# A change to a kernel

A Trainium2 kernel in raw Bass. Each change is traced through the code before it is run; then its result is given, and at the end why.

## The inputs

From the reference program:

~~~python
kernel_name = 'mk_adaln_attn_ffn_d1_seqx_r4_8f3e18'
~~~

The reference program's inputs, by name, type and shape:

~~~text
x: float32 [2, 1024, 256]
itok_Sx32_0_1023: int32 [1024, 32]
condB_uprev: float32 [2]
condB_tauraws: float32 [2]
cond_256: float32 [2, 64]
condB_bn2: float32 [2]
cond_1024: float32 [2, 256]
mask_SxS_bk0: bool [1024, 1024]
mask_Sx32_bk1: bool [1024, 32]
L0_cond_Wq: float32 [256, 256]
L0_cond_bq: float32 [256]
L0_cond_Wk: float32 [256, 256]
L0_cond_bk: float32 [256]
L0_cond_Wv: float32 [256, 256]
L0_cond_bv: float32 [256]
L0_cond_Wo: float32 [256, 256]
L0_cond_bo: float32 [256]
L0_attn_W_kqv: float32 [768, 256]
L0_attn_b_kqv: float32 [768]
L0_attn_W_proj: float32 [256, 256]
L0_attn_b_proj: float32 [256]
L0_cond2_tau_ctx: float32 []
L0_cond2_Wg: float32 [256, 512]
L0_cond2_bg: float32 [256]
L0_cond2_Wn1: float32 [64, 256]
L0_cond2_bn1: float32 [64]
L0_cond2_Wsoma: float32 [256, 256]
L0_cond2_bsoma: float32 [256]
L0_cond2_Wtemp: float32 [256, 256]
L0_cond2_btemp: float32 [256]
L0_cond2_Wout: float32 [256, 256]
L0_cond2_gamma: float32 [256]
L0_cond2_beta: float32 [256]
L0_ffn_router_w: float32 [8, 256]
L0_ffn_rg: float32 [8, 256, 1024]
L0_ffn_ru: float32 [8, 256, 1024]
L0_ffn_rd: float32 [8, 1024, 256]
L0_ffn_sg: float32 [256, 2048]
L0_ffn_su: float32 [256, 2048]
L0_ffn_sd: float32 [2048, 256]
~~~

## The kernel

This version passes the check below. Parts that the changes do not touch are left out, as marked.

~~~python
from contextlib import ExitStack
import concourse.bass as bass
from concourse import mybir
ALU = mybir.AluOpType
ACT = mybir.ActivationFunctionType
AX = mybir.AxisListType
F32 = mybir.dt.float32
BF16 = mybir.dt.bfloat16
F16 = mybir.dt.float16
U8 = mybir.dt.uint8
I32 = mybir.dt.int32
U32 = mybir.dt.uint32
P = 128
B, S, D, H = 2, 1024, 256, 16
DH = D // H
T = B * S
DC = D // P
NT = S // P
HALF = 512
NH = S // HALF
QUAD = 4
NQ = H // QUAD
HB = P // QUAD
K_SPARSE = 32
LAMBDA_MAX, ALPHA, SPARSE_THRESHOLD = 10.0, 5.0, 1.0
SCALE = 1.0 / DH ** 0.5
SPANS = P // K_SPARSE
SPAN = S // SPANS
GROUP = 32
GROUPS = SPAN // GROUP
N_PROB = 6
PARTS = 3
Q_PART = [0, 1, 2, 0, 1, 0]
K_PART = [0, 1, 0, 1, 0, 2]
ROWS = DH * len(Q_PART)
ROWS_M = ROWS + PARTS
NEG = -1e30
HUGE = 1e30
HN = D // 4
ND = 2
E, TOPK = 8, 2
I_R, I_S = 4 * D, 8 * D
CAP = max(int(1.25 * T / E), 1)
SLOTS = E * CAP
ZEROED = 5
TILES = 3
ROOM = TILES * P
PAIRS_OF = QUAD // 2
LEAD = 0.6
FIN_STEPS = 6
FIN_AT = (0, 1, 1, 3, 3, 5, 6, 7)
STACK_LOADS, LATER = 7, 4
EARLY_PRODUCTS = (4, 0)
DEN_FIRST = (8, 12)
PAUSE = ("pause",)
GAP = [PAUSE] * 8
POOL_UNITS = (0, 1, 3, 4, 5, 7)
PV_LAG = 4
SPLIT_FIRST, SPLIT_AT = (1, 1, 1), (1, 4, 5)
SETS_FIRST, SETS = 4, 2
TURNS = [*range(0, NT, 2), *range(1, NT, 2)]
HOTS, ROW_BUFS = 3, 4
BANKED = ("product", "v", "max", "turn", "y", "resid", "listed")
BANKS = 3
MIXED = ("n1", "mod", "gate", "soma", "temp", "tok", "hT")
STEPS_PER_COLUMN = 2
WEIGHT_KINDS = ("wabs", "wsum", "wsplit")
MIX_KINDS = (*MIXED, "mixprep", "ctx", "gated", "mul", "scan", "blend", "temporal", "inner", "stat", "ln", "hnorm", "square", "rms", "inv", "resid")
STAT_LAG = 3
BLOCKS, EARLY = 4, 2
BLOCK_AT = (1, 3, 0, 2)
RAW_AT = (0, 2)
EXPONENT = 0x7F800000
TOP = 2.0 ** 14
PAIRED = ((0, 0), (0, 1), (1, 0))
EARLY_AT = {0: (0.12, 0.2, 0.3, 0.4), 1: (0.42, 0.62, 0.72, 0.82)}
COLUMNS_S, COLUMNS_R = I_S // P, I_R // P
CHUNKS = T // HALF
TPC = HALF // P
FAR = 1e5
LN_EPS = 1e-5
RMS_EPS = 1.1920928955078125e-07
CF = dict(ident=(0, P), sel_num=(P, 2 * P), sel_den=(3 * P, 2 * P), iota_e=(5 * P, E), slot_e=(5 * P + E, E))
CF_W = 5 * P + 2 * E
CB = dict(ident=(0, P), neg_qk=(P, P), neg_kq=(2 * P, P), before=(3 * P, P), ones=(4 * P, P), iota=(5 * P, P))
CB_W = 6 * P
CB_AT = dict(ident=0, neg_qk=HALF, before=HALF + P, ones=HALF + 2 * P, iota=HALF + 3 * P)
JOBS = [(att, b, q) for att, b in ((0, 0), (0, 1), (1, 0), (1, 1)) for q in range(NQ)]
class Signal:
    def __init__(self, handle, keys, step=1):
        self.handle, self.step = handle, step
        self.value = {k: (i + 1) * step for i, k in enumerate(keys)}
        self.total = len(self.value) * step
    def after(self, key):
        return self.handle, self.value[key]
    @property
    def end(self):
        return self.handle, self.total
class Psum:
    def __init__(self, tiles, full, empty, keys):
        self.tiles, self.full, self.empty = tiles, full, empty
        n = len(tiles)
        self.turn = {k: (i % n, i // n) for i, k in enumerate(keys)}
    def tile(self, key):
        return self.tiles[self.turn[key][0]]
    def filled(self, key):
        i, n = self.turn[key]
        return self.full[i], n + 1
    def emptied(self, key):
        i, n = self.turn[key]
        return self.empty[i], n + 1
    def vacant(self, key):
        i, n = self.turn[key]
        return self.empty[i], n
    def full_sem(self, key):
        return self.full[self.turn[key][0]]
    def empty_sem(self, key):
        return self.empty[self.turn[key][0]]
class Waits:
    def __init__(self, engine):
        self.engine, self.known = engine, {}
    def wait_ge(self, mark):
        handle, value = mark
        if value > self.known.get(id(handle), 0):
            self.known[id(handle)] = value
            self.engine.wait_ge(handle, value)
def to_pool(n, u):
    return JOBS[n][0] == 0 and u % 8 in POOL_UNITS
def place(n, u):
    if JOBS[n][0]:
        half, v = (0, u) if u < NT else (1, u - NT)
    else:
        half, v = divmod(u, PAIRS_OF * NT)
    return half, *divmod(v, PAIRS_OF)
def units_of(n):
    return 3 * NT if JOBS[n][0] else PAIRS_OF * NH * NT
def unit_at(n, half, kt, pair):
    return (half * NT if JOBS[n][0] else half * PAIRS_OF * NT) + kt * PAIRS_OF + pair
def first_of(n, half, kt):
    return max(kt * P - half * HALF, 0) if JOBS[n][0] else 0
def last_kt(n, half):
    return TPC * (half + 1) - 1 if JOBS[n][0] else NT - 1
def on_diagonal(n, half, kt):
    return JOBS[n][0] == 1 and kt >= half * TPC
def projection(att, b):
    return [("product", att, b, qk, mc, h) for qk in range(2) for mc in range(DC) for h in range(NH)]
def with_splits(plan, at):
    out, due = [], []
    for u in plan:
        out.append(u)
        if u[0] in BANKED:
            due = [(wait - 1, part) for wait, part in due]
            out += [part for wait, part in due if wait == 0]
            due = [(wait, part) for wait, part in due if wait]
        if u[0] == "product":
            due += [(wait, (part, *u[1:])) for wait, part in zip(at, ("second", "middle", "third"))]
    return out + [part for _, part in sorted(due, key=lambda z: z[0])]
def maxima(n):
    causal = JOBS[n][0] == 1
    return [("max", n, h, qt, half) for h in range(QUAD) for qt in range(NT) for half in range(NH)
            if not causal or half * HALF < (qt + 1) * P]
def max_width(u):
    _, n, _, qt, half = u
    return min((half + 1) * HALF, (qt + 1) * P if JOBS[n][0] else S) - half * HALF
def finish(n):
    return [("fin", n, k) for k in range(FIN_STEPS)]
def mix_stages(b):
    def products(name, *key):
        return [(name, b, *key, h) for h in range(NH)]
    gates = [("ctx", b, 0), products("n1"), ("ctx", b, 1), PAUSE]
    gates.append([u for d in range(ND) for u in products("mod", d)] + products("gate", 0))
# ... lines 172 to 177 left out
    traces += [("inner", b, mc) for mc in range(DC)]
    tokens, tiles = [], range(b * NT, (b + 1) * NT)
    for t in range(b * NT, (b + 1) * NT + STAT_LAG):
        tokens += [("tok", b, t)] if t in tiles else []
        tokens += [("stat", b, t - STAT_LAG)] if t - STAT_LAG in tiles else []
    tokens += [("ln", b), PAUSE, PAUSE] + [("hnorm", b, g) for g in range(NT // TPC)] + [PAUSE] * 3
    tokens += [("hT", b, g, c) for g in range(NT // TPC) for c in range(DC)]
    return gates, traces, tokens + [("square", b), PAUSE, PAUSE, PAUSE, ("rms", b)]
def flat(units):
    return [v for u in units for v in (u if isinstance(u, list) else [u]) if v != PAUSE]
def mix_plan(b):
    plan = []
    for u in [u for stage in mix_stages(b) for u in stage if u != PAUSE]:
        if u[0] in ("scan", "temporal", "stat") and plan[-1][0] in ("mul", "blend", "tok"):
            plan[-1] = [plan[-1], u]
        else:
            plan.append(u)
    return plan
STAGES = {0: lambda: [("mixprep",)] + mix_stages(0)[0], 1: lambda: mix_stages(0)[1], 2: lambda: mix_stages(0)[2]}
def halves(chains, n=4):
    return [[z for u in part for z in (u, PAUSE, PAUSE)] for part in (chains[:n], chains[n:])]
def spread(items, lo, hi, cost):
    total = sum(cost(u) for u in items)
    at, out = 0.0, []
    for u in items:
        out.append((lo + (hi - lo) * at / total, u))
        at += cost(u)
    return out
def cut(items, share, cost):
    total, at, k = sum(cost(u) for u in items), 0.0, 0
    while k < len(items) and at + cost(items[k]) / 2 < share * total:
        at += cost(items[k])
        k += 1
    return items[:k], items[k:]
def max_cost(u):
    return 120 + max_width(u) if u[0] == "max" else 0 if u[0].endswith("load") else 900
def with_tables(steps):
    out = []
    for t in range(NT):
        out.append(("kb", 1, t))
        if t + 2 < NT:
            out.append(("kb_load", 1, t + 2))
        out += [u for u in steps if u[3] == t]
    return out
def max_stream(n):
    def of_job(m):
        if m >= len(JOBS):
            return []
        return with_tables(maxima(m)) if JOBS[m] == (0, 1, 0) else maxima(m)
    mine, after = of_job(n + 1), of_job(n + 2)
    if n:
        mine = cut(mine, 1 - LEAD, max_cost)[1]
    after = cut(after, 1 - LEAD, max_cost)[0]
    out = spread(mine, 0, LEAD, max_cost) if mine else []
    if n + 1 < len(JOBS):
        steps = finish(n + 1) + [None] + [("turn", n + 1)]
        out += [(LEAD + FIN_AT[k] / units_of(n), u) for k, u in enumerate(steps) if u]
    return out + (spread(after, LEAD, 1, max_cost) if after else [])
def first_plan():
    products = sorted(projection(0, 0), key=lambda u: u[4])
    n = len(products) // 2
    plan = products[:n]
    for g in range(GROUPS):
        plan += [("count", g)] + products[n + g:n + g + 1]
    plan = with_splits(plan, SPLIT_FIRST)
    stored = plan.index(("third", *products[n - 1][1:]))
    plan = plan[:stored + 1] + [("stack", 0)] + plan[stored + 1:] + [("lam",)]
    rows = [(0, t, half) for half in range(NH) for t in range(NT)]
    tables = [[("kw", *k), ("kw_sum", *k)] + [("kw_load", *z) for z in rows[i + 2:i + 3]] for i, k in enumerate(rows)]
    for t in range(NT):
        tables[NT - 2 + t].append(("count_store", t))
    for h in range(NH):
        tables[-2 - h].append(("x1", h))
    plan += [("kw_load", *k) for k in rows[:2]]
    steps = maxima(0)
    for k, t in enumerate(TURNS):
        plan += [("turn_count", t), ("kb", 0, t)] + [u for u in steps if u[2:4] == (0, t)]
        if k >= 2:
            plan += tables.pop(0)
    for k, u in enumerate([u for u in steps if u[2]]):
        plan.append(u)
        if k % 4 == 0 and tables:
# ... lines 260 to 263 left out
def outputs(att, b):
    return [("y" if att == 0 else "resid", b, mc, half) for mc in range(DC) for half in range(NH)]
def behind_job(n):
    att, b, q = JOBS[n]
    loads, units = [], []
    if n == 1:
        loads += [("late_loads",), ("kb_load", 1, 0), ("kb_load", 1, 1)]
# ... lines 271 to 277 left out
    if q % 2 and n + 1 < len(JOBS):
        gap, later = (stage[:len(stage) // 2], stage[len(stage) // 2:]) if stage else (GAP, GAP)
        loads.insert(0, ("num", att, b, q // 2))
        units += [PAUSE] * (LATER if (att, q) == (1, 1) else 0) + gap + [("inv", att, b, q // 2)] + later + [("times", att, b, q // 2)]
    else:
        units += stage
    if q == NQ - 1 and n + 1 < len(JOBS):
        units += GAP + outputs(att, b)
    return loads, units
def weight_units(name, k):
    zs = range(1 if name == "r" else 2)
    return [("wabs", name, k, z) for z in zs], [("wsum", name, k)], [("wsplit", name, k, z) for z in zs]
def early_weights(opened):
    out = [(opened + 0.03 * j, 2, j, units) for j, units in enumerate(weight_units("r", 0))]
    for k, at in EARLY_AT.items():
        for j, units in enumerate([[("ffnload", k)], *weight_units("s", k)]):
            out.append((opened + (1 - opened) * at[j], 3 + k, j, units))
    return out
def attention_plan():
    plan = []
    extras, more = halves(projection(0, 1))
    late, behind, begun = [], [], -1
    queue = [(n, u) for n in range(len(JOBS)) for u in range(units_of(n))]
    for i in range(len(queue) + PV_LAG):
# ... lines 302 to 305 left out
        if n != begun:
# ... lines 307 to 311 left out
            ends = [sum(cost[:k + 1]) / sum(cost) for k in range(last)]
            opened = ends[PV_LAG] if n else 0
            loads = [("stack", n + 2)] if n + 2 < len(JOBS) else []
            if n:
                front, units = behind_job(n - 1)
                loads += front
                extras += units
                if JOBS[n - 1][0] == 0 and JOBS[n - 1][2] == NQ - 1:
                    one, more = halves(projection(1, JOBS[n - 1][1]), EARLY_PRODUCTS[JOBS[n - 1][1]])
                    extras += one
            steps = [(opened + (0.9 - opened) * k / len(extras), 0, k, f) for k, f in enumerate(extras)]
            steps += [(at, 1, k, f) for k, (at, f) in enumerate(max_stream(n))]
            if n == len(JOBS) - 1:
                steps += early_weights(opened)
            steps = [(at, f) for at, _, _, f in sorted(steps)]
            extras, more = more, []
        if u == (PV_LAG + 1 if n else 0):
# ... lines 329 to 332 left out
        now = []
        while steps and (u >= last - 1 or steps[0][0] < ends[u]):
            now.append(steps.pop(0)[1])
        plan += flat(now[:1])
        if i < len(queue):
            plan.append(("score", n, u))
        if 0 < i <= len(queue):
            m, v = queue[i - 1]
            if JOBS[m][0] == 0 and not to_pool(m, v):
                plan.append(("weigh", m, v))
        plan += flat(now[1:])
        if i >= PV_LAG:
            m, v = queue[i - PV_LAG]
# ... lines 346 to 355 left out
    plan.append(("o", len(JOBS) - 1, 1))
    return first_plan() + with_splits(flat(plan), SPLIT_AT)
def route_plan(b):
    return [("logit", b), ("soft", b), ("pick", b)] + [PAUSE] * (4 * b) + [("pos", b), ("slots", b), ("send", b)]
def shared_plan(tc, others, at=None):
    plan = []
    for i in range(COLUMNS_S):
        plan.append(("gu", "s", tc, i))
        plan += at.get(i, []) if at else []
        if i:
            plan.append(("down", "s", tc, i - 1))
        for _ in range(STEPS_PER_COLUMN):
            if others:
                plan += flat([others.pop(0)])
    return plan + [("resT", tc), ("down", "s", tc, COLUMNS_S - 1)]
def expert_units(x):
    absolute, total, split = weight_units("e", x)
    return {0: absolute[:1], 1: absolute[1:], 2: total, 3: split[:1], 4: split[1:], 5: [("eload", x + 1)] * (x + 1 < E)}
def tail_plan():
    last, route = (1, 1, NQ // 2 - 1), route_plan(0)
    others = [("num", *last), *route[:3], ("inv", *last), *route[3:5], ("times", *last), *route[5:], PAUSE]
    others += [outputs(1, 1)[k:k + NH] for k in (0, NH)] + mix_plan(1)
    blocks = {}
    for k, i in ((EARLY, 1), (EARLY + 1, 6)):
        for j, units in enumerate(weight_units("s", k)):
            blocks[i + j] = units
        blocks[i + 2] = blocks[i + 2] + [("ffnload", k + 1)] * (k + 1 < BLOCKS)
    plan = [("ffnload", EARLY)] + shared_plan(0, others, blocks) + shared_plan(1, others) + flat(others)
    plan += [("eload", 0), ("down_load", 0), ("down_load", 1)]
    plan += shared_plan(2, route_plan(1), {i + COLUMNS_S - COLUMNS_R: z for i, z in expert_units(0).items()}) + [("fetch", 0)]
    for x in range(E):
        ahead = expert_units(x + 1) if x + 1 < E else {}
        for i in range(COLUMNS_R):
            plan.append(("gu", "e", x, i))
            plan += ahead.get(i, [])
            if i:
                plan.append(("down", "e", x, i - 1))
            if i == 3 and x + 1 < E:
                plan.append(("fetch", x + 1))
        plan.append(("down", "e", x, COLUMNS_R - 1))
        if x + 2 < E:
            plan.append(("down_load", x + 2))
        plan.append(("eout", x))
    tiles = [(t, k) for t in range(B * NT) for k in range(TOPK)]
    last = B * NT - TPC
    plan += [("gather", t) for t in range(AHEAD)]
    others = [PAUSE] * 4
    for t in range(B * NT):
        others += [[("combine", t), ("gather", t + AHEAD)] if t + AHEAD < B * NT else ("combine", t)]
    plan += shared_plan(CHUNKS - 1, others) + flat(others)
    return plan + [("total", t) for t in range(last, B * NT, 2)]
AHEAD = 4
def build(nc, A, out):
    with ExitStack() as ctx:
        def sem(name):
            return ctx.enter_context(nc.semaphore(name))
        def signal(name, keys, step=1):
            return Signal(sem(name), keys, step)
        def sb(name, shape, dt=F32, scope=None):
            return (scope or ctx).enter_context(nc.sbuf_tensor("sb_" + name, shape, dt))
        def dram(name, shape, dt):
            return nc.dram_tensor(name, shape, dt, kind="Internal").ap()
        def chunks(ap):
            return ap.rearrange("(c p) m -> p c m", p=P)
# ... lines 420 to 426 left out
        ATT = attention_plan()
        TAIL = tail_plan()
        PLAN = ATT + TAIL
        def of(*kinds):
            return [u for u in PLAN if u[0] in kinds]
        wide = [ctx.enter_context(nc.psum_tensor(f"wide{i}", [P, 2 * HALF], F32)) for i in range(3)]
        bank = [ctx.enter_context(nc.psum_tensor(f"bank{i}", [P, HALF], F32)) for i in range(2)]
        pv_bank, third = wide[2][:, 0:HALF], wide[2][:, HALF:2 * HALF]
        def tail_uses():
            keys = []
            for u in TAIL:
                if u[0] in (*MIXED, "resid", "logit", "pos", "wsum"):
                    keys.append(u)
                elif u[0] == "fetch":
                    keys += [("xT", u[1], c) for c in range(DC)]
            return keys
        def score_uses():
            return of("count", "turn_count", "score", "gu")
        banked = [u for u in ATT if u[0] in BANKED + MIXED + ("wsum",)]
        BK = Psum(bank + [third], [sem(f"bank_full{i}") for i in range(BANKS)],
                  [sem(f"bank_empty{i}") for i in range(BANKS)], banked)
        BT = Psum(bank, [sem(f"tail_full{i}") for i in range(2)], [sem(f"tail_empty{i}") for i in range(2)], tail_uses())
        SC = Psum(wide[:2], [sem(f"wide_full{i}") for i in range(2)], [sem(f"wide_empty{i}") for i in range(2)],
                  score_uses())
        PV = Psum([pv_bank], [None], [sem("pv_empty")], [u[1:] for u in of("o")])
        ACC = Psum(wide[2:], [None], [sem("acc_empty")], [("acc", *u[1:3]) for u in of("down") if u[3] == 0])
        def ring(u):
            return BK if u in BK.turn else BT
        cf = sb("const_f32", [P, P + 2 * E])
        cb = sb("const_bf16", [P, 2 * HALF], BF16)
        F = dict(ident=cf[:, 0:P], iota_e=cf[:, P:P + E], slot_e=cf[:, P + E:P + 2 * E])
        C = {k: cb[:, a:a + P] for k, a in CB_AT.items()}
# ... lines 459 to 466 left out
        def carve(*shape, rows=P):
            n = 1
            for k in shape:
                n *= k
            piece = pool_of_words[0:rows, carved[0]:carved[0] + n]
            carved[0] += n
            return piece.rearrange("p (a b) -> p a b", b=shape[1]) if len(shape) > 1 else piece
# ... lines 474 to 489 left out
        WEIGHTS = {u[1:]: i for i, u in enumerate(of("wsum"))}
# ... lines 491 to 494 left out
        got = [w[:, c] for w in (w_soma, w_temp, w_g) for c in range(w.shape[1])]
        assert AHEAD == len(got) // TOPK
        bias = sb("bias", [P, NT, S], BF16)
        h_tok = bias[:].rearrange("p a t -> p (a t)").bitcast(F32).rearrange("p (t n) -> p t n", n=D)
# ... lines 499 to 507 left out
        def s1(name, shape, dt=F32):
            return sb(name, shape, dt, ph1)
# ... lines 510 to 558 left out
        SPLIT = {
# ... lines 560 to 571 left out
        def s2(name, shape, dt=F32):
            return sb(name, shape, dt, ph2)
        COLS, ROWS_B = I_S // BLOCKS, COLUMNS_S // BLOCKS
        w_ffn = s2("ffn", [P, BLOCKS, 3, DC * COLS])
        ws16 = [[w_ffn[:, k, z].bitcast(F16).rearrange("p (s c m) -> p s c m", s=2, c=DC) for z in range(2)] for k in BLOCK_AT]
        wsd = [w_ffn[:, k, 2].rearrange("p (i n) -> p i n", n=D) for k in BLOCK_AT]
        sil = s2("sil", [P, 2, HALF])
        act_s = s2("act_s", [P, 3, HALF])
        best_f = s2("best_f", [P, B * NT, TOPK])
        lmax = s2("lmax", [P, B * NT])
        pick = s2("pick", [P, TOPK, B * NT, E])
        mask = s2("mask", [P, B * NT, E], BF16)
        before = s2("before", [P, B * NT + 1, E], BF16)
        far = s2("far", [P, B * NT, E])
        slot = s2("slot", [P, TOPK, B * NT])
        slot_w = s2("slot_w", [P, TOPK, B * NT], U32)
        slot_r = s2("slot_r", [P, TOPK, B * NT], U32)
        gain = s2("gain", [P, TOPK, B * NT])
# ... lines 590 to 595 left out
        def big_at(k, n):
            return big[:, k * S:(k + n) * S]
        act_e = big_at(12, 3)[:, 0:I_R // P * ROOM].rearrange("p (i n) -> p i n", n=ROOM)
        def columns_of(ap):
            return [ap[:, c] for c in range(ap.shape[1])]
# ... lines 601 to 603 left out
        MIX = [dict(ctx=in_y1, gate=in_gate, gated=in_gate, tr=[in_y1, in_gate], soma=in_hT, mod=in_hT, h1=in_gate[0][0:HN],
# ... lines 605 to 607 left out
        def w_slot(k):
            o = 3 * 2 * S * k
            g, u, dn = (big[:, o + j * 2 * S:o + (j + 1) * 2 * S] for j in range(3))
            return (*(z.bitcast(F16).rearrange("p (s c m) -> p s c m", s=2, c=DC) for z in (g, u)),
                    dn.rearrange("p (i n) -> p i n", i=I_R // P))
        expert_w = [w_slot(0), w_slot(1)]
        def raw_of(name, k, z):
            if name == "r":
                return w_rt
            if name == "e":
                return xT[:, :, 0:S] if z else pool_of_words[:, 0:DC * I_R].rearrange("p (c m) -> p c m", c=DC)
            piece = w_ffn[:, RAW_AT[z], 2] if k < EARLY else fetched[:, z * DC * COLS:(z + 1) * DC * COLS]
            return piece.rearrange("p (c m) -> p c m", c=DC)
        def parts_of(name, k, z):
            return w_rt16 if name == "r" else expert_w[k % 2][z] if name == "e" else ws16[k][z]
        def scale_of(name, k, z):
            return w_scale[:, WEIGHTS[name, k], z:z + 1]
        def gain_of(of_, x, i, z):
            key = WEIGHTS[("s", i // ROWS_B) if of_ == "s" else ("e", x)]
            return w_gain[:, key, z:z + 1]
# ... lines 628 to 641 left out
        PRODUCTS = {ab: [u for u in of("product") if u[1:3] == ab] for ab in ((0, 0), (0, 1), (1, 0), (1, 1))}
        SET = {u[1:]: i % len(SPLIT[ab]) for ab, us in PRODUCTS.items() for i, u in enumerate(us)}
# ... lines 644 to 653 left out
        PAIRS = [u[1:] for u in of("num")]
# ... lines 655 to 712 left out
        OUT_TILES = [u[1] for u in of("combine") if u[1] < B * NT - TPC] + [u[1] + k for u in of("total") for k in range(2)]
        done = signal("store_out", OUT_TILES, 16)
        V = {ab: [u for u in of("v") if u[1:3] == ab] for ab in ((0, 0), (0, 1), (1, 0), (1, 1))}
        LAST_PV = {n: [u for u in of("pv") if u[1] == n][-1] for n in range(len(JOBS))}
# ... lines 717 to 721 left out
        def heads_of(ap):
            return ap.rearrange("p (g t) -> p g t", g=PAIRS_OF)
        def prob_tile(key):
            return heads_of(prob[:, prob_at[key] % N_PROB, :])
        def weight_of(n, u):
            half, kt, _ = place(n, u)
            return weight[:, kt, half * HALF:(half + 1) * HALF].unsqueeze(1).broadcast_to([P, PAIRS_OF, HALF])
        def weight_ready(n, u):
            half, kt, _ = place(n, u)
            return weight_made(JOBS[n][1], kt, half)
        def weight_made(b, kt, half):
            return BK.emptied(("listed", b, kt, half)) if b else weight_p.after((b, kt, half, "sum"))
        def prob_vacant(key):
            i = prob_at[key] - N_PROB
            if i < 0:
                return ([z.end for z in count_qk_done] + [count_kq_done.end, weight_p.end, SC.filled(("turn_count", TURNS[-1]))] +
                        parts_stored(0, 0))
            return [pvdone.after(prob_use[i])]
        OUTS = {(att, b): [u for u in of("resid" if att else "y") if u[1] == b] for att in range(2) for b in range(B)}
        KWS = [u[1:] for u in of("kw")]
        MAXES = {n: [u for u in of("max") if u[1] == n] for n in range(len(JOBS))}
        TOKS = of("tok")
        NORMED = {(b, g): (("hnorm", b, g), "shift") for b in range(B) for g in range(NT // TPC)}
        IN_JUNK = {u: i for i, u in enumerate([u for u in of("max") if JOBS[u[1]][0] == 0 or u[3] // TPC == u[4]])}
        JUNKED = list(IN_JUNK)
        COUNTED = ("count", GROUPS - 1)
        def parts_stored(att, b, mcs=range(DC)):
            last = {SET[u[1:]]: u for u in PRODUCTS[att, b] if u[4] in mcs}
            return [parts_done[k].after((*u[1:], PARTS - 1)) for k, u in last.items()]
        def unit_ready(n, u):
            if on_diagonal(n, *place(n, u)[0:2]):
                return capped_p.after((n, u))
            return weigh_p.after((n, u)) if to_pool(n, u) else SC.emptied(("score", n, u))
        def down_done(kind, x, i):
            final = (COLUMNS_S if kind == "s" else COLUMNS_R) - 1
            return acc_done.after((kind, x)) if i == final else down_done_p.after(("down", kind, x, i))
        attention_done = [BK.emptied(u) for u in banked[-BANKS:]] + [PV.emptied((len(JOBS) - 1, NH - 1))]
        mixer_done = [ring(TOKS[-1]).filled(TOKS[-1]), mix_d.end, ln_d.after((("square", B - 1), NT - 1))]
        GUS = of("gu")
        GU = {u: i for i, u in enumerate(GUS)}
        GUS_S = [u for u in GUS if u[1] == "s"]
        SHARED = {u: i for i, u in enumerate(GUS_S)}
# ... lines 764 to 766 left out
        def _(e):
            w = Waits(e)
            def fetch_in(name, dst, src):
                e.dma_start(dst, src).then_inc(load[name].handle, 16)
# ... lines 771 to 780 left out
            def load_block(k):
                if k:
                    for z in range(2):
                        w.wait_ge(low_d.after(("wsplit", "s", k - 1, z)))
                for z, name in enumerate(("sg", "su")):
                    e.dma_start(raw_of("s", k, z), chunks(A[name])[:, :, k * COLS:(k + 1) * COLS]
                                ).then_inc(raw_in["s", z].handle, 16)
                e.dma_start(wsd[k], chunks(A["sd"])[:, k * ROWS_B:(k + 1) * ROWS_B]).then_inc(ffn_in[k].handle, 16)
# ... lines 789 to 840 left out
                    def all_parts(qk, n_parts):
                        return parts[att, b, qk, 0:n_parts].rearrange("p d h t -> (p d) h t")[:, heads]
                    def one_part(qk, part):
                        return parts[att, b, qk, part][:, heads].rearrange("d h t -> d (h t)")
# ... lines 845 to 934 left out
            for u in TAIL:
# ... lines 936 to 948 left out
                elif kind == "down_load":
# ... lines 950 to 953 left out
                    else:
                        w.wait_ge(down_done("e", x - 2, COLUMNS_R - 1))
                    e.dma_start(expert_w[x % 2][2], chunks(A["rd"][x])).then_inc(expert_in[x % 2].handle, 16)
                elif kind in ("num", "inv"):
                    division(u)
                elif kind == "fetch":
# ... lines 960 to 964 left out
                    for z in range(2):
                        w.wait_ge(low_d.after(("wsplit", "s", BLOCKS - 1, z)))
                    rows = slots_in[x * CAP:(x + 1) * CAP, :]
                    e.dma_start(xg[:, x % 2, 0:2], rows[0:2 * P, :].rearrange("(t p) n -> p t n", p=P)
# ... lines 969 to 977 left out
                elif kind == "combine" and u[1] in OUT_TILES[0:-TPC]:
                    t = u[1]
                    w.wait_ge(comb_d.after((t, TOPK - 1)))
                    e.dma_start(out[t * P:(t + 1) * P, :], y[:, t]).then_inc(done.handle, 16)
                elif kind == "total":
# ... lines 983 to 987 left out
        def _(e):
# ... lines 989 to 1000 left out
            def times(u):
                w.wait_ge(num_in[u[3]].after((*u[1:], 2 * QUAD - 1)))
                w.wait_ge(inv_in.after((*u[1:], 2 * QUAD - 1)))
                e.tensor_tensor(o_norm[:, u[3]], o_norm[:, u[3]], inv_b, ALU.mult).then_inc(times_p.handle, 1)
# ... lines 1005 to 1044 left out
            for u in TAIL:
                if u == ("eload", 0):
                    for z in range(2):
                        w.wait_ge(low_d.after(("wsplit", "s", BLOCKS - 1, z)))
                    e.memset(xg[CAP - 2 * P:P, :, TILES - 1], 0.0).then_inc(padded.handle, 1)
                    w.wait_ge(padded.after("rows"))
# ... lines 1051 to 1080 left out
        def _(e):
# ... lines 1082 to 1095 left out
            def act_out(u, dst, fn, bias_):
                h = u[-1]
                w.wait_ge(ring(u).filled(u))
                e.activation(dst[:, h * HALF:(h + 1) * HALF], ring(u).tile(u)[0:dst.shape[0]], fn,
                             bias=bias_).then_inc(ring(u).empty_sem(u), 1)
            def mix(u):
# ... lines 1102 to 1133 left out
                elif kind == "tok":
                    w.wait_ge(ring(u).filled(u))
                    e.activation(h_tok[:, u[2]], ring(u).tile(u)[:, 0:D], ACT.Copy).then_inc(ring(u).empty_sem(u), 1)
# ... lines 1137 to 1140 left out
                elif kind == "hT":
# ... lines 1142 to 1144 left out
                    e.activation(hT[b][:, 0, c, g * HALF:(g + 1) * HALF], ring(u).tile(u)[:], ACT.Copy,
# ... lines 1146 to 1150 left out
            def weight_high(u):
                _, name, k, z = u
                w.wait_ge(scale_d.after((("wsum", name, k), "scale")))
                if name == "e" and k >= 2:
                    w.wait_ge(SC.filled(("gu", "e", k - 2, COLUMNS_R - 1)))
                elif name == "e":
                    for mark in mixer_done:
                        w.wait_ge(mark)
                e.activation(parts_of(name, k, z)[:, 0], raw_of(name, k, z), ACT.Copy,
                             scale=scale_of(name, k, z)).then_inc(high_a.handle, 1)
            for u in ATT:
                kind = u[0]
                if kind == "product":
# ... lines 1164 to 1183 left out
                    e.activation(val, BK.tile(u)[:], ACT.Identity, bias=bcol[:, 2 * att + qk, mc:mc + 1], scale=scale)
                    e.activation(hi, BK.tile(u)[:], ACT.Identity, bias=bcol[:, 2 * att + qk, mc:mc + 1],
# ... lines 1186 to 1189 left out
                elif kind == "count":
                    g = u[1]
                    w.wait_ge(SC.filled(u))
                    e.activation(counts.rearrange("p k (s t) -> p s k t", s=SPANS)[:, :, :, g * GROUP:(g + 1) * GROUP],
                                 SC.tile(u)[:].rearrange("p (t s k) -> p s k t", s=SPANS, k=NT),
# ... lines 1195 to 1215 left out
                elif kind == "turn_count":
# ... lines 1217 to 1222 left out
                    e.activation(count_row[k % ROW_BUFS], SC.tile(u)[:, 0:HALF].bitcast(BF16),
# ... lines 1224 to 1249 left out
                elif kind == "score":
                    _, n, v = u
                    first = first_of(n, *place(n, v)[0:2])
                    sc, p = heads_of(SC.tile(u)[:]), prob_tile(u[1:])
# ... lines 1254 to 1260 left out
                elif kind == "turn":
# ... lines 1262 to 1265 left out
                    e.activation(mrow[:, 0], BK.tile(u)[0:PARTS * QUAD].bitcast(BF16),
# ... lines 1267 to 1274 left out
                elif kind == "y":
# ... lines 1276 to 1282 left out
                    e.activation(y1[:, mc, half * HALF:(half + 1) * HALF], BK.tile(u)[:], ACT.Identity,
# ... lines 1284 to 1290 left out
            for u in TAIL:
# ... lines 1292 to 1300 left out
                elif kind == "gu":
# ... lines 1302 to 1306 left out
                    e.activation(sil[:, i % 2, 0:n], SC.tile(u)[:, 0:n], ACT.Silu,
                                 scale=gain_of(*u[1:], 0)).then_inc(silu_a.handle, 1)
                elif kind == "down" and u[1] == "s" and u[3] == COLUMNS_S - 1 and u[2] + 1 < CHUNKS:
                    tc = u[2]
                    acc = ACC.tile(("acc", "s", tc))
# ... lines 1312 to 1316 left out
                elif kind == "fetch":
                    x = u[1]
                    for c in range(DC):
                        w.wait_ge(BT.filled(("xT", x, c)))
                        if x >= 2:
                            w.wait_ge(SC.filled(("gu", "e", x - 2, COLUMNS_R - 1)))
                        e.activation(xgT[:, x % 2, 0, c], BT.tile(("xT", x, c))[:, 0:CAP], ACT.Copy,
                                     scale=h_scale[:, 0:1]).then_inc(turned_a.handle, 1)
        @block.vector
        def _(e):
# ... lines 1327 to 1373 left out
            def emptied(*u):
                return ring(u).emptied(u)
            def mix(u):
# ... lines 1377 to 1509 left out
                elif kind == "hT":
# ... lines 1511 to 1513 left out
                    e.scalar_tensor_tensor(out=hT[b][:, 1, c, cols], in0=ring(u).tile(u)[:], scalar=h_scale[:, 0:1],
# ... lines 1515 to 1518 left out
                elif kind == "resid":
# ... lines 1520 to 1522 left out
                    e.scalar_tensor_tensor(out=o, in0=ring(u).tile(u)[:], scalar=bcol[:, 5, mc:mc + 1], in1=o, op0=ALU.add,
                                           op1=ALU.add).then_inc(ring(u).empty_sem(u), 1)
            def weights(u):
# ... lines 1526 to 1534 left out
                elif kind == "wsum":
# ... lines 1536 to 1539 left out
                    e.tensor_scalar(t, ring(u).tile(u)[:, 0:n], 1e-30, None, ALU.max).then_inc(ring(u).empty_sem(u), 1)
# ... lines 1541 to 1555 left out
            for u in ATT:
# ... lines 1557 to 1574 left out
                elif kind == "v":
# ... lines 1576 to 1582 left out
                    e.tensor_tensor(v_aug[:, kt, :, 0:DH], BK.tile(u)[:, 0:D].rearrange("p (h d) -> p h d", h=H),
                                    bv[:, att, :].rearrange("p (h d) -> p h d", h=H),
                                    ALU.add).then_inc(BK.empty_sem(u), 1)
                elif kind == "max":
# ... lines 1587 to 1594 left out
                    if u not in IN_JUNK:
                        e.tensor_reduce(acc, BK.tile(u)[:, 0:hi - lo], AX.X, ALU.max).then_inc(BK.empty_sem(u), 1)
# ... lines 1597 to 1600 left out
                    if att:
                        e.tensor_tensor_reduce(
                            out=junk[:, i % 2, 0:hi - lo], in0=BK.tile(u)[:, 0:hi - lo], in1=above[:, HALF - (hi - lo):],
# ... lines 1604 to 1606 left out
                    e.tensor_tensor_reduce(
                        out=junk[:, i % 2, 0:hi - lo], in0=BK.tile(u)[:, 0:hi - lo], in1=bias[:, qt, lo:hi], scale=1.0, scalar=-3e38,
# ... lines 1609 to 1628 left out
                elif kind == "listed":
# ... lines 1630 to 1632 left out
                    e.tensor_tensor(o, BK.tile(u)[:], o, ALU.add).then_inc(BK.empty_sem(u), 1)
                elif kind == "weigh":
# ... lines 1635 to 1641 left out
                    e.scalar_tensor_tensor(out=p, in0=heads_of(SC.tile(key_)[:]), scalar=HUGE, in1=weight_of(n, v),
# ... lines 1643 to 1648 left out
            for u in TAIL:
# ... lines 1650 to 1654 left out
                elif kind == "fetch":
                    x = u[1]
                    for c in range(DC):
                        key_ = ("xT", x, c)
                        w.wait_ge(turned_a.after(key_))
                        e.scalar_tensor_tensor(out=xgT[:, x % 2, 1, c], in0=BT.tile(key_)[:, 0:CAP], scalar=h_scale[:, 0:1],
                                               in1=xgT[:, x % 2, 0, c], op0=ALU.mult, op1=ALU.subtract
                                               ).then_inc(BT.empty_sem(key_), 1)
                elif kind == "logit":
# ... lines 1664 to 1668 left out
                    e.tensor_tensor(lg, BT.tile(u)[:, 0:NT * E].rearrange("p (t x) -> p t x", t=NT),
# ... lines 1670 to 1676 left out
                elif kind == "pick":
# ... lines 1678 to 1688 left out
                    w.wait_ge(route_d.after((b, "best")))
                    e.tensor_copy(best_f[:, ts], best[:, ts, 0:TOPK]).then_inc(sr, 1)
                    e.tensor_reduce(gsum[:, ts], top8[:, ts, 0:TOPK], AX.X, ALU.add).then_inc(sr, 1)
                    w.wait_ge(route_d.after((b, "sum")))
                    e.reciprocal(gsum[:, ts], gsum[:, ts]).then_inc(sr, 1)
# ... lines 1694 to 1706 left out
                elif kind == "slots":
                    b = u[1]
                    ts = slice(b * NT, (b + 1) * NT)
                    pos = BT.tile(("pos", b))[:, 0:NT * E].rearrange("p (t x) -> p t x", t=NT)
# ... lines 1711 to 1725 left out
                elif kind == "gu":
# ... lines 1727 to 1729 left out
                    gu = SC.tile(u)
# ... lines 1731 to 1734 left out
                    else:
                        dst = act_e[:, i, 0:CAP]
                        if x:
                            w.wait_ge(down_done("e", x - 1, COLUMNS_R - 1))
                        else:
                            for mark in mixer_done:
# ... lines 1741 to 1744 left out
                elif kind == "eout":
                    x = u[1]
                    acc = ACC.tile(("acc", "e", x))
# ... lines 1748 to 1773 left out
                elif kind == "total":
                    t, k = u[1], u[1] % TPC
                    acc = ACC.tile(("acc", "s", CHUNKS - 1))
                    w.wait_ge(comb_d.after((t + 1, TOPK - 1)))
                    w.wait_ge(acc_done.after(("s", CHUNKS - 1)))
                    e.tensor_tensor(y[:, t:t + 2], acc[:, k * D:(k + 2) * D].rearrange("p (t n) -> p t n", t=2),
                                    y[:, t:t + 2], ALU.add).then_inc(total_d.handle, 1)
        @block.tensor
        def _(e):
            w = Waits(e)
            def output(u):
                _, b, mc, half = u
                att = int(u[0] == "resid")
                w.wait_ge(load["wproj" if att else "wo"].end)
                for c in range(DC):
                    w.wait_ge(times_p.after((att, b, c)))
                w.wait_ge(ring(u).vacant(u))
                for c in range(DC):
                    i = e.matmul(ring(u).tile(u)[:], wo[:, c, mc * P:(mc + 1) * P],
                                 o_norm[:, c, half * HALF:(half + 1) * HALF], start=(c == 0), stop=(c == DC - 1))
                i.then_inc(ring(u).full_sem(u), 1)
            def product(u, K, wt, src, rows=P):
                h = u[-1]
                w.wait_ge(ring(u).vacant(u))
                for k in range(K):
                    i = e.matmul(ring(u).tile(u)[0:rows], wt(k), src(k)[:, h * HALF:(h + 1) * HALF], start=(k == 0),
                                 stop=(k == K - 1))
                i.then_inc(ring(u).full_sem(u), 1)
            def mix(u):
# ... lines 1803 to 1822 left out
                elif kind == "tok":
# ... lines 1824 to 1826 left out
                    for c in range(DC):
                        i = e.matmul(ring(u).tile(u)[:, 0:D], m["soma"][c][:, t % NT * P:(t % NT + 1) * P], w_out[:, c],
                                     start=(c == 0), stop=(c == DC - 1))
                    i.then_inc(ring(u).full_sem(u), 1)
                else:
# ... lines 1832 to 1835 left out
                    for k in range(TPC):
                        i = e.transpose(ring(u).tile(u)[:, k * P:(k + 1) * P],
                                        h_tok[:, b * NT + TPC * g + k, c * P:(c + 1) * P], F["ident"])
                    i.then_inc(ring(u).full_sem(u), 1)
            def total(u):
                _, name, k = u
                n = 1 if name == "r" else 2
                w.wait_ge(abs_d.after(("wabs", name, k, n - 1)))
                w.wait_ge(ring(u).vacant(u))
                e.matmul(ring(u).tile(u)[:, 0:n], C["ones"], w_max[:, WEIGHTS[name, k], 0:n], start=True,
                         stop=True).then_inc(ring(u).full_sem(u), 1)
            for u in ATT:
# ... lines 1848 to 1850 left out
                elif kind == "product":
# ... lines 1852 to 1861 left out
                    for c in range(DC):
                        i = e.matmul(BK.tile(u)[:], w_kqv[:, c, col:col + P], src[:, c, h * HALF:(h + 1) * HALF],
                                     start=(c == 0), stop=(c == DC - 1))
                    i.then_inc(BK.full_sem(u), 1)
                elif kind == "v":
# ... lines 1867 to 1876 left out
                    for c in range(DC):
                        i = e.matmul(BK.tile(u)[:, 0:D], src[c][:, kt * P:(kt + 1) * P], w_kqv[:, c, 2 * D:3 * D],
                                     start=(c == 0), stop=(c == DC - 1))
                    i.then_inc(BK.full_sem(u), 1)
                elif kind == "listed":
# ... lines 1882 to 1884 left out
                    e.matmul(BK.tile(u)[:], keep[:], listed_w[u[2] % 2], start=True, stop=True).then_inc(BK.full_sem(u), 1)
                elif kind == "count":
                    g = u[1]
                    acc = SC.tile(u)
# ... lines 1889 to 1894 left out
                elif kind == "turn_count":
                    turned = SC.tile(u)[:, 0:HALF].bitcast(BF16)
# ... lines 1897 to 1901 left out
                elif kind == "max":
# ... lines 1903 to 1905 left out
                    bk = BK.tile(u)
# ... lines 1907 to 1911 left out
                elif kind == "turn":
                    n = u[1]
                    out_rows = BK.tile(u)[0:PARTS * QUAD].bitcast(BF16)
# ... lines 1915 to 1920 left out
                elif kind == "score":
# ... lines 1922 to 1924 left out
                    sc = SC.tile(u)
# ... lines 1926 to 1961 left out
            for u in TAIL:
# ... lines 1963 to 1972 left out
                elif kind == "logit":
# ... lines 1974 to 1979 left out
                    for t in range(NT):
                        for k, (c, hp, wp) in enumerate(terms):
                            i = e.matmul(BT.tile(u)[:, t * E:(t + 1) * E], hT[b][:, hp, c, t * P:(t + 1) * P],
                                         w_rt16[:, wp, c], start=(k == 0), stop=(k == len(terms) - 1))
                    i.then_inc(BT.full_sem(u), 1)
                elif kind == "pos":
                    b = u[1]
                    bk = BT.tile(u)
# ... lines 1988 to 1993 left out
                elif kind == "gu":
                    _, of_, x, i = u
                    n = HALF if of_ == "s" else CAP
                    gu = SC.tile(u)
# ... lines 1998 to 2021 left out
                elif kind == "down":
                    _, of_, x, i = u
                    acc = ACC.tile(("acc", of_, x))
# ... lines 2025 to 2035 left out
                    else:
# ... lines 2037 to 2039 left out
                        for t in range(TILES):
                            m = e.matmul(acc[:, t * D:(t + 1) * D], act_e[:, i, t * P:(t + 1) * P], wd_[:, i],
                                         start=(i == 0 and t % 2 == 0), stop=(i == COLUMNS_R - 1),
                                         skip_group_check=True)
                        m.then_inc((acc_done if i == COLUMNS_R - 1 else down_done_p).handle, 1)
                elif kind == "resT":
                    tc = u[1]
                    acc = ACC.tile(("acc", "s", tc))
# ... lines 2048 to 2052 left out
                elif kind == "fetch":
# ... lines 2054 to 2056 left out
                    for c in range(DC):
                        key_ = ("xT", x, c)
                        w.wait_ge(BT.vacant(key_))
                        for t in range(TILES):
                            m = e.transpose(BT.tile(key_)[:, t * P:(t + 1) * P], xg[:, x % 2, t, c * P:(c + 1) * P], F["ident"])
# ... lines 2062 to 2085 left out
    def by_span(m):
        return np.ascontiguousarray(m.reshape(SPANS, SPAN, K_SPARSE).transpose(0, 2, 1)).reshape(P, SPAN)
# ... lines 2088 to 2119 left out
def kernel(**inputs):
    import concourse.bacc as bacc
    import numpy as np
    from concourse.bass_utils import run_bass_kernel_spmd
    arrays = layout(inputs)
    nc = bacc.Bacc("TRN2", target_bir_lowering=False, num_devices=1)
    A = {k: nc.dram_tensor(k, v.shape, mybir.dt.from_np(v.dtype), kind="ExternalInput").ap()
         for k, v in arrays.items()}
    out = nc.dram_tensor("out", (T, D), F32, kind="ExternalOutput").ap()
    build(nc, A, out)
    r = run_bass_kernel_spmd(nc, [arrays], core_ids=[0])
    return np.asarray(r.results[0]["out"]).reshape(B, S, D)
~~~

## The check

Each version is built for the chip and then run in the instruction-level simulator with its race detector on. The run must end, and the outputs must be finite and agree with the reference within bounds. A version can fail by a data race, a semaphore race, a deadlock, NaN or inf, wrong values, a read of memory that it has not written, or a refusal by the build. The simulator fills memory that was never written with NaN and refuses most reads of bytes that still belong to an earlier tile.

## Change 1, to the kernel above

~~~diff
--- before.py
+++ after.py
@@ -73,7 +73,10 @@
 EXPONENT = 0x7F800000
 TOP = 2.0 ** 14
 PAIRED = ((0, 0), (0, 1), (1, 0))
-EARLY_AT = {0: (0.12, 0.2, 0.3, 0.4), 1: (0.42, 0.62, 0.72, 0.82)}
+EARLY_AT = (0.08, 0.16, 0.26, 0.36, 0.46, 0.6, 0.74)
+BLOCK_COLUMNS = {1: (0, 1, 2, 2, 3), 2: (3, 4, 5, 6, 7), 3: (7, 8, 9, 10, 11)}
+EXPERT_COLUMNS, FIRST_COLUMNS = (0, 1, 3, 4, 5), (6, 7, 9, 10, 12)
+DOWN_LAG = 2
 COLUMNS_S, COLUMNS_R = I_S // P, I_R // P
 CHUNKS = T // HALF
 TPC = HALF // P
@@ -287,12 +290,13 @@
 def weight_units(name, k):
     zs = range(1 if name == "r" else 2)
     return [("wabs", name, k, z) for z in zs], [("wsum", name, k)], [("wsplit", name, k, z) for z in zs]
+def weight_steps(name, k):
+    absolute, total, split = weight_units(name, k)
+    return [*absolute, *total, *split]
 def early_weights(opened):
     out = [(opened + 0.03 * j, 2, j, units) for j, units in enumerate(weight_units("r", 0))]
-    for k, at in EARLY_AT.items():
-        for j, units in enumerate([[("ffnload", k)], *weight_units("s", k)]):
-            out.append((opened + (1 - opened) * at[j], 3 + k, j, units))
-    return out
+    steps = [("ffnload", 0), *weight_steps("s", 0), ("ffnload", 1)]
+    return out + [(opened + (1 - opened) * at, 3, j, u) for j, (at, u) in enumerate(zip(EARLY_AT, steps))]
 def attention_plan():
     plan = []
     extras, more = halves(projection(0, 1))
@@ -362,41 +366,46 @@
     for i in range(COLUMNS_S):
         plan.append(("gu", "s", tc, i))
         plan += at.get(i, []) if at else []
-        if i:
-            plan.append(("down", "s", tc, i - 1))
+        if i >= DOWN_LAG:
+            plan.append(("down", "s", tc, i - DOWN_LAG))
         for _ in range(STEPS_PER_COLUMN):
             if others:
                 plan += flat([others.pop(0)])
+    plan += [("down", "s", tc, i) for i in range(COLUMNS_S - DOWN_LAG, COLUMNS_S - 1)]
     return plan + [("resT", tc), ("down", "s", tc, COLUMNS_S - 1)]
-def expert_units(x):
-    absolute, total, split = weight_units("e", x)
-    return {0: absolute[:1], 1: absolute[1:], 2: total, 3: split[:1], 4: split[1:], 5: [("eload", x + 1)] * (x + 1 < E)}
+def at_columns(columns, steps, then=()):
+    out = {}
+    for i, u in zip(columns, steps):
+        out.setdefault(i, []).append(u)
+    out[columns[-1]] += then
+    return out
+def expert_units(x, columns):
+    return at_columns(columns, weight_steps("e", x), [("eload", x + 1)] * (x + 1 < E))
 def tail_plan():
     last, route = (1, 1, NQ // 2 - 1), route_plan(0)
     others = [("num", *last), *route[:3], ("inv", *last), *route[3:5], ("times", *last), *route[5:], PAUSE]
     others += [outputs(1, 1)[k:k + NH] for k in (0, NH)] + mix_plan(1)
     blocks = {}
-    for k, i in ((EARLY, 1), (EARLY + 1, 6)):
-        for j, units in enumerate(weight_units("s", k)):
-            blocks[i + j] = units
-        blocks[i + 2] = blocks[i + 2] + [("ffnload", k + 1)] * (k + 1 < BLOCKS)
+    for k, columns in BLOCK_COLUMNS.items():
+        for i, units in at_columns(columns, weight_steps("s", k), [("ffnload", k + 1)] * (EARLY <= k < BLOCKS - 1)).items():
+            blocks[i] = blocks.get(i, []) + units
     plan = [("ffnload", EARLY)] + shared_plan(0, others, blocks) + shared_plan(1, others) + flat(others)
     plan += [("eload", 0), ("down_load", 0), ("down_load", 1)]
-    plan += shared_plan(2, route_plan(1), {i + COLUMNS_S - COLUMNS_R: z for i, z in expert_units(0).items()}) + [("fetch", 0)]
+    plan += shared_plan(2, route_plan(1), expert_units(0, FIRST_COLUMNS))
+    plan[-3:-3] = [("fetch", 0)]
     for x in range(E):
-        ahead = expert_units(x + 1) if x + 1 < E else {}
+        ahead = expert_units(x + 1, EXPERT_COLUMNS) if x + 1 < E else {}
         for i in range(COLUMNS_R):
             plan.append(("gu", "e", x, i))
             plan += ahead.get(i, [])
-            if i:
-                plan.append(("down", "e", x, i - 1))
+            if i >= DOWN_LAG:
+                plan.append(("down", "e", x, i - DOWN_LAG))
             if i == 3 and x + 1 < E:
                 plan.append(("fetch", x + 1))
-        plan.append(("down", "e", x, COLUMNS_R - 1))
+        plan += [("down", "e", x, i) for i in range(COLUMNS_R - DOWN_LAG, COLUMNS_R)]
         if x + 2 < E:
             plan.append(("down_load", x + 2))
         plan.append(("eout", x))
-    tiles = [(t, k) for t in range(B * NT) for k in range(TOPK)]
     last = B * NT - TPC
     plan += [("gather", t) for t in range(AHEAD)]
     others = [PAUSE] * 4
~~~

### Trace

1. The hunks, in order.
 - Constants: `EARLY_AT` becomes seven fractions; `BLOCK_COLUMNS`, `EXPERT_COLUMNS`, `FIRST_COLUMNS` and `DOWN_LAG = 2` are new.
 - `weight_steps` flattens five weight units. Beside the units of `"r"`, `early_weights` now emits ffnload 0, the steps of block 0 and ffnload 1 only, so the weight steps of `("s", 1)` leave ATT. They use `w_max`, the rings, `low_d` and `raw_in`.
 - `shared_plan`: the down products lag by two columns (`act_s`, `sil`, SC, ACC).
 - `at_columns` and `expert_units`: weight steps are spread over columns.
 - `tail_plan`: blocks 1 to 3 are placed by column; fetch 0 moves ahead of the last three units of chunk 2; the expert downs lag by two; `tiles` goes.

2. Do the new lists have the right lengths and types? `weight_steps("s", k)` is wabs 0, wabs 1, wsum, wsplit 0, wsplit 1: five entries against five columns. `early_weights` zips seven fractions with 1 + 5 + 1 steps. Its entries are tuples instead of lists, and `flat` wraps a non-list as `[u]`. The sort keys `(at, 3, j)` are distinct. `out[columns[-1]] += then` extends a list by a list or by an empty tuple. `tiles` has no printed reader. Construction closes.

3. Does a lag of two overrun `act_s` or SC? COLUMNS_S is 2048/128 = 16. TensorE order is gu 0, gu 1, gu 2, down 0, gu 3, down 1, and so on. `act_s` has three columns, so column 3 replaces column 0, whose down 0 stands in front of gu 3. A middle trip: gu 9 reuses column 0 of the ring, and down 6 follows gu 8. At the end, gu 15, down 13, down 14, resT, down 15. SC keeps its own filled and emptied counts in an unchanged gu sequence. The three-column buffer supports this lag.

4. Are the experts' downs safe? COLUMNS_R is 8, and `act_e[:, i, ...]` has one column per i, so the lag needs no extra space. The rewrite by expert x waits for `down_done("e", x - 1, COLUMNS_R - 1)`; the two trailing downs of x-1 are planned before gu 0 of x. `down_load` and `eout` still follow the last down. ACC keys come from downs with `u[3] == 0`, one per x in the same order. No cycle appears there.

5. Fetch 0: `plan[-3:-3]` puts it before down 14, resT and down 15. `route_plan(1)` has 3 + 4 pauses + 3 = 10 entries, two per column, so send 1 is planned by column 4. The xg load waits for both wsplits of block 3, which are planned in chunk 0. BT keys are rebuilt from TAIL, so the ring's order follows the move. `xgT` is filled earlier, but after the mixer, whose units all precede chunk 2. Nothing printed objects.

6. Are the weights split before use? ROWS_B is 4, so block 1 serves columns 4 to 7, block 2 columns 8 to 11, block 3 columns 12 to 15. The last wsplits stand at columns 3, 7 and 11, each before the next gu. Expert 0 ends its split at column 12 of chunk 2. Ring membership holds too: `wsum` is in both `banked` and `tail_uses`, so wsum of `("s", 1)` moves from BK to BT. These close.

7. The loads. Block 3: `EARLY <= k < BLOCKS - 1` holds for k = 2 only, so ffnload 3 stands at column 7 just after wsplit z1 of block 2. Block 1 is loaded in ATT after wsplit z1 of block 0 (0.74 after 0.6). Block 2, however, keeps `plan = [("ffnload", EARLY)] + shared_plan(0, ...)`, in front of everything in TAIL. `load_block` begins:
 `if k: for z in range(2): w.wait_ge(low_d.after(("wsplit", "s", k - 1, z)))`.
 For k = 2 this needs both wsplits of block 1. Before the change those were in ATT; now they are at columns 2 and 3 of chunk 0, after ffnload 2 in the plan.

8. Is that only a stall? The wait holds the queue that owns `load_block`. The same block's TAIL loop contains `elif kind in ("num", "inv"): division(u)`, so num and inv DMAs of the last pair queue behind it. The plan for chunk 0, with two units of `others` per column:
 - ffnload 2 (waits for wsplit 1, z = 0 and 1);
 - column 0: gu 0, wabs 1 z0, num, logit;
 - column 1: gu 1, wabs 1 z1, soft, pick;
 - column 2: gu 2, wsum 1, wsplit 1 z0, down 0, inv, pos;
 - column 3: gu 3, wsplit 1 z1, wabs 2 z0, down 1, slots, times.
 The list is `num, route[:3], inv, route[3:5], times`, so inv is the fifth entry and falls in column 2. It stands before wsplit 1 z1.

9. Which engine does inv's arithmetic? `"inv"` is in `MIX_KINDS`, which points to a `mix` function of VectorE or ScalarE; `mix` and `division` are partly left out. `times` waits for `num_in` and `inv_in`, both DMA results, and `behind_job` puts a gap between num and inv for the arrival of num's data. A reciprocal of denominators fetched by the num DMA would be waited for at inv by the compute engine. The wsplit uses both engines: ScalarE in `weight_high`, and the part that signals `low_d`. Whichever of the two handles inv, its in-order stream reaches inv in column 2 before its part of wsplit 1 z1 in column 3.

10. The cycle then reads: the DMA-issuing queue waits at ffnload 2 for `low_d` of wsplit 1 z1; that unit is behind inv on VectorE or ScalarE; inv waits for data of the num DMA; num is behind ffnload 2 on the queue. No timing breaks it, since each engine issues its stream in program order. Can the wait have been satisfied already? `Waits.known` skips a wait only when an equal or greater value was waited for; this queue earlier waited only for block 0 (ffnload 1), a smaller mark. So the wait is emitted.

11. What would dissolve the cycle? If the denominators came through a DMA issued before the tail, or inv ran on GpSimd, the queue would be released at column 3 and the rest would follow. The unseen lines decide that; the gap after num and the place of inv in `MIX_KINDS` speak against it. Memory at ffnload 2 is otherwise guarded: `wsd[2]` is `w_ffn[:, 0, 2]`, the raw place `RAW_AT[0]` of block 1, and that same wait protects it.

12. Weighing. Lists, lag, rings, fetch and experts close. The one fault is ffnload 2, left at the head of TAIL while the split that it waits for moved behind inv. It would stop every schedule with no race first. The forecast is a deadlock, with the remaining doubt in the unprinted lines of inv and division.

Verdict before the run: it deadlocks (chance of passing: 20 in 100).

### Result

The version deadlocked.

~~~text
DeadlockException: Deadlock detected!
simulate(): machine quiescent with 6 timeline(s) still parked — deadlock:
  Core 0: DVE waits for SP, SP waits for DVE.
  Core 0: DVE is stuck at I-8005 (Reciprocal, kernel.py:1527): load_den (Sem165) is 896 and must be >= 1024. SP I-951 (DMACopy, kernel.py:810) would add 16, but comes 4 instructions after I-946, where SP is stuck; 7 more instructions would add to it.
  Core 0: SP is stuck at I-946 (DMACopy, kernel.py:795): dve_weight_low (Sem139) is 4 and must be >= 5. DVE I-8010 (TensorScalarPtr, kernel.py:1563) would add 1, but comes 3 instructions after I-8005, where DVE is stuck; 20 more instructions would add to it.
  Core 0: PL is stuck at I-2075 (EventSemaphore, just before kernel.py:1013): load_num1 (Sem164) is 384 and must be >= 512. SP I-961 (DMACopy, kernel.py:823) would add 16, but comes 13 instructions after I-946, where SP is stuck; 7 more instructions would add to it.
  Core 0: PE is stuck at I-14726 (EventSemaphore, just before kernel.py:2028): dve_weight_low (Sem139) is 4 and must be >= 5. DVE I-8010 (TensorScalarPtr, kernel.py:1563) would add 1, but comes 3 instructions after I-8005, where DVE is stuck; 20 more instructions would add to it.
  Core 0: ACT is stuck at I-4162 (EventSemaphore, just before kernel.py:1316): wide_full0 (Sem110) is 234 and must be >= 235. PE I-14738 (Matmult, kernel.py:2028) would add 1, but comes 12 instructions after I-14726, where PE is stuck; 61 more instructions would add to it.
~~~

## Trying a fix

Steps 7 to 10 found it: SP I-946 is ffnload 2, needing dve_weight_low 5 (it is 4) from DVE I-8010, behind the Reciprocal I-8005, whose load_den is 896 of 1024. The load must follow wsplit 1 z1, where the column table already places ffnload 3.

~~~diff
--- before.py
+++ after.py
@@ -388,7 +388,7 @@
     blocks = {}
     for k, columns in BLOCK_COLUMNS.items():
-        for i, units in at_columns(columns, weight_steps("s", k), [("ffnload", k + 1)] * (EARLY <= k < BLOCKS - 1)).items():
+        for i, units in at_columns(columns, weight_steps("s", k), [("ffnload", k + 1)] * (k < BLOCKS - 1)).items():
             blocks[i] = blocks.get(i, []) + units
-    plan = [("ffnload", EARLY)] + shared_plan(0, others, blocks) + shared_plan(1, others) + flat(others)
+    plan = shared_plan(0, others, blocks) + shared_plan(1, others) + flat(others)
     plan += [("eload", 0), ("down_load", 0), ("down_load", 1)]
     plan += shared_plan(2, route_plan(1), expert_units(0, FIRST_COLUMNS))
~~~

SP now meets num in column 0 and inv in column 2 before ffnload 2 in column 3, which follows wsplit 1 z1 and precedes wabs 2 z0, so every wait points backwards in the plan. Blocks 2 and 3 are still loaded once each, in order. The risk is an unprinted wait tied to the old head of TAIL, or a later fault in fetch 0 or the expert columns that the deadlock hid. A pass is likelier than not. Chance of passing: 77 in 100.

The patched version passed the check.

The run confirms that the cycle is gone; the patched version was not run on a chip. The patch cures the fault: the wait stays and the load moves. The load could not have started before wsplit 1 z1 in column 3 in any case, since that is what it waits for. In the plan, wabs 2 z0 now follows the load directly. The cause's "where the column table already places ffnload 3" is inexact: that load follows wsplit 2 z1 at column 7. "every wait points backwards" also covers left-out lines, which makes it a guess. Neither edit was tested alone.

## Why change 1 failed

The rule is that of the code's counted waits on in-order streams: a wait may not stand on a queue in front of work that the awaited engine must first consume. In the passing kernel `early_weights` kept both wsplits of block 1 in ATT, so DVE reached them before the `inv` of the last pair in TAIL, and the load at the head of TAIL was harmless.

A chip would hang too (not run): the waits are real semaphores, and the Trainium skill's page on debugging hangs names an unsatisfiable set of waits as a cause.

The trace in hindsight. Steps 7 to 10 decided it, and they hold. Recounting agrees with them: inv is fifth in `others` and so falls in column 2, and wsplit 1 z1 falls in column 3.

Steps 9 and 11 rested on left-out lines of `mix` and `division`: the engine of inv, and whether its denominators come by a DMA behind the load. The message settles both against the escape that step 11 allowed. Lists, lag, rings, fetch and experts raised no second fault, and the patched version, which keeps them, passed.

To carry over. When a change moves a producer later in a shared plan, find every unit left earlier in that plan whose wait names it, and check what else its queue carries. If the producer's engine must first wait for later work of that queue, the two stop each other.
